# A change to a kernel

A Trainium2 kernel in raw Bass. Each change is traced through the code before it is run; then its result is given, and at the end why.

## The inputs

From the reference program:

~~~python
kernel_name = 'mk_macaron_d1_jaxref_r8_6f883d'
~~~

The reference program's inputs, by name, type and shape:

~~~text
L0_attn_x: float32 [8, 512, 128]
L0_attn_W_dq: float32 [64, 128]
L0_attn_W_uq: float32 [128, 64]
L0_attn_W_dkv: float32 [64, 128]
L0_attn_W_uk: float32 [128, 64]
L0_attn_W_uv: float32 [128, 64]
L0_attn_W_o: float32 [128, 128]
L0_ffn_wqkv: float32 [2, 128, 1536]
L0_ffn_q_scale: float32 [2, 64]
L0_ffn_k_scale: float32 [2, 64]
L0_ffn_wo: float32 [2, 512, 128]
L0_ffn_ln_g: float32 [2, 128]
L0_ffn_ln_b: float32 [2, 128]
L0_ffn_w1: float32 [2, 128, 682]
L0_ffn_b1: float32 [2, 682]
L0_ffn_w2: float32 [2, 341, 128]
L0_ffn_b2: float32 [2, 128]
~~~

## The kernel

This version passes the check below. Parts that the changes do not touch are left out, as marked.

~~~python
from contextlib import ExitStack
import numpy as np
import concourse.bass as bass
from concourse import mybir
F32 = mybir.dt.float32
BF16 = mybir.dt.bfloat16
ALU = mybir.AluOpType
ACT = mybir.ActivationFunctionType
AX_X = mybir.AxisListType.X
P = 128
W = 64
NH, DH = 8, 64
NG, DG = 16, 8
EPS = 1e-5
BIG = -1e30
LG = 4
def shape_constants(T):
    half = np.arange(0, DH, 2, dtype=np.float32)
    inv = (1.0 / np.float32(10000.0) ** (half / np.float32(DH))).astype(np.float32)
    t = np.arange(T, dtype=np.float32)
    f = t[:, None] * inv[None, :]
    base = ((half + np.float32(0.4 * DH)) / np.float32(1.4 * DH)).astype(np.float32)
# ... lines 23 to 35 left out
def macaron(nc, x, W_dq, W_uq, W_dkv, W_uk, W_uv, W_o, wqkv, q_scale, k_scale, wo, ln_g, ln_b,
            w1, b1, w2, b2, consts, out):
    B, T, C = x.shape
    DEPTH, HID = w2.shape[0], w2.shape[1]
    NT = T // P
    NB = 2
    NS = NB * NT
    QL = W_dq.shape[0]
    HC = -(-HID // 3)
    HCS = [HC, HC, HID - 2 * HC]
    CH = NH * DH // P
    top = ExitStack()
    with top:
        stack = [top]
        phase = [0]
        def sb(name, shape, dt=F32):
            return stack[-1].enter_context(nc.sbuf_tensor(f"{name}_{phase[0]}", shape, dt))
        def sem(name):
            return stack[-1].enter_context(nc.semaphore(f"{name}_{phase[0]}"))
        BK = [top.enter_context(nc.psum_tensor(f"bank{i}", [P, 512], F32)) for i in range(8)]
        ROPE = NT * 4 * DH
        cst = sb("cst", [P, ROPE + 4 * P + NG])
        ident = cst[:, ROPE + 3 * P:ROPE + 4 * P]
# ... lines 59 to 63 left out
        wo_s = sb("wo_s", [P, DEPTH, CH, P])
        w1_s = sb("w1_s", [P, DEPTH, 2 * HID])
# ... lines 66 to 76 left out
        X = sb("X", [P, NS, P])
        U = sb("U", [P, NS, P])
# ... lines 79 to 81 left out
        def end_phase(sems):
            for s in sems:
                nc.sync.sem_clear(s)
            nc.all_engine_barrier()
            phase[0] += 1
        with ExitStack() as scope:
# ... lines 88 to 96 left out
            LOADS = [0]
            with nc.Block() as block:
                @block.sync
                def _(sp):
                    def load(dst, src):
                        sp.dma_start(dst, src).then_inc(loaded, 16)
                        LOADS[0] += 16
# ... lines 104 to 121 left out
                NL = LOADS[0]
                @block.gpsimd
                def _(pool):
                    nc.gpsimd.memset(meanw[:, :], 1.0 / C).then_inc(preset, 1)
                    nc.gpsimd.memset(ones[:, :], 1.0).then_inc(preset, 1)
                    nc.gpsimd.memset(mhalf[:, :], -0.5).then_inc(preset, 1)
# ... lines 128 to 183 left out
        def norm_phase(first, it):
            with ExitStack() as scope:
                stack.append(scope)
                x_in = sem("x_in"); var_ok = sem("var_ok"); rstd_ok = sem("rstd_ok"); st = sem("st"); done = sem("done")
                with nc.Block() as block:
                    @block.sync
                    def _(sp):
                        if first:
                            for b in range(NB):
                                sp.dma_start(X[:, b * NT:(b + 1) * NT, :],
                                             x[it * NB + b].rearrange("(t p) c -> p t c", p=P)).then_inc(x_in, 16)
                    @block.gpsimd
                    def _(pool):
                        pool.wait_ge(var_ok, 1)
                        nc.gpsimd.tensor_tensor(rstd[:, :], rstd[:, :], mhalf[:, 0:NS], ALU.pow).then_inc(rstd_ok, 1)
                    @block.vector
                    def _(dve):
# ... lines 201 to 204 left out
                        for s in range(NS):
                            dve.wait_ge(st, s + 1)
                            nc.vector.bn_aggr(mv[:, s, :], stats[:, s, :]).then_inc(st, 1)
                        dve.wait_ge(st, 2 * NS)
                        nc.vector.tensor_scalar(rstd[:, :], mv[:, :, 1], EPS, None, ALU.add).then_inc(var_ok, 1)
                        dve.wait_ge(rstd_ok, 1)
                        for s in range(NS):
                            nc.vector.tensor_scalar(U[:, s, :], X[:, s, :], mv[:, s, 0:1], rstd[:, s:s + 1],
                                                    ALU.subtract, ALU.mult).then_inc(done, 1)
                stack.pop()
                end_phase([x_in, var_ok, rstd_ok, st, done])
        def ffn_phase():
            with ExitStack() as scope:
                stack.append(scope)
                HT = sb("HT", [P, NB, T + 1])
                HT2 = sb("HT2", [P, NB, T + 1])
                RA = sb("RA", [P, 2, 2, NH, DH])
                RB = sb("RB", [P, 2, NH, DH])
                SQ = sb("SQ", [P, 2 * NH, DH])
                SS = sb("SS", [P, 2 * NH])
                RN = sb("RN", [P, 2, 2 * NH])
                QZ = sb("QZ", [P, NH, P])
                KT = sb("KT", [P, CH, NB, W + T])
                VB = sb("VB", [P, NB, NT, NH, DH + 1])
                VA = sb("VA", [P, NB, NT, NH, DH + 1])
                PR = sb("PR", [P, NH, P])
                PT = sb("PT", [P, NH, P])
                NMX = sb("NMX", [P, NH])
                RS = sb("RS", [P, NH])
                ON = sb("ON", [P, NH, DH])
                OT = sb("OT", [P, CH, P])
                U2 = sb("U2", [P, 2, P])
                U2B = sb("U2B", [P, 2, P])
                DT = sb("DT", [P, P]); SQ2 = sb("SQ2", [P, P]); DG_ = sb("DG_", [P, P]); HN = sb("HN", [P, P])
                VE = sb("VE", [P, 1]); RV = sb("RV", [P, 1])
                GL = sb("GL", [HC, 3, P]); GLU = sb("GLU", [HC, 3, P])
                S = {n: sem(n) for n in (
# ... lines 242 to 245 left out
                NU = DEPTH * NS
                STEPS = range(NU + 5)
                def unit(n):
                    s = n % NS
                    return n // NS, s // NT, s % NT, s
                def live(n):
                    return 0 <= n < NU
                with nc.Block() as block:
                    @block.tensor
                    def _(pe):
                        readers = [None] * 8
                        def claim(k, name, count):
                            if readers[k]:
                                pe.wait_ge(*readers[k])
                            readers[k] = (S[name], count)
                        pe.wait_ge(S["preset"], 6)
                        for n in STEPS:
                            a, b, c, d, e = n, n - 2, n - 3, n - 4, n - 5
                            if live(b):
                                for g, name, read in ((0, "qT_in", "qz_ok"), (1, "kT_in", "kt_ok")):
                                    pe.wait_ge(S["rot_ok"], 2 * b + 1 + g)
                                    claim(3 + g, read, b + 1)
                                    for j in range(CH):
                                        last = pe.transpose(BK[3 + g][:, j * P:(j + 1) * P],
                                                            RA[:, b % 2, g, 2 * j:2 * j + 2, :], ident)
                                    last.then_inc(S[name], 1)
                            if live(e):
                                pe.wait_ge(S["dg_ok"], e + 1)
                                claim(6, "hn_ok", e + 1)
                                nc.tensor.matmul(BK[6][:, 0:P], ones[:, :], DG_[:, :],
                                                 start=True, stop=True).then_inc(S["bc_in"], 1)
                            if live(a):
                                if a >= NS:
                                    pe.wait_ge(S["u3_ok"], a - NS + 1)
                                claim(5, "ht_ok", a + 1)
                                pe.transpose(BK[5][:, 0:P], U[:, unit(a)[3], :], ident).then_inc(S["uT_in"], 1)
                            if live(c):
                                l, bb, t, s = unit(c)
                                pe.wait_ge(S["pt0_ok"], c + 1)
                                pe.wait_ge(S["pt1_ok"], c + 1)
                                pe.wait_ge(S["va_ok"], c + 1)
                                claim(7, "on_ok", 2 * c + 1)
                                claim(2, "on_ok", 2 * c + 2)
                                for h in range(NH):
                                    for w in range(2):
                                        V = (VA, VB)[w]
                                        o = (h % 4) * (DH + 1)
                                        last = nc.tensor.matmul(
                                            BK[(7, 2)[h // 4]][w * W:(w + 1) * W, o:o + DH + 1],
                                            PT[:, h, w * W:(w + 1) * W], V[:, bb, t, h, :], start=True, stop=True)
                                last.then_inc(S["o_in"], 1)
                            if live(e):
                                l, bb, t, s = unit(e)
                                pe.wait_ge(S["hn_ok"], e + 1)
                                for g, k, name, read in ((1, 1, "w1g_in", "gl_ok"), (0, 0, "w1a_in", "glu_ok")):
                                    claim(k, read, e + 1)
                                    for j in range(3):
                                        o = g * HID + j * HC
                                        last = nc.tensor.matmul(BK[k][0:HCS[j], j * P:(j + 1) * P],
                                                                w1_s[:, l, o:o + HCS[j]], HN[:, :],
                                                                start=True, stop=True)
                                    last.then_inc(S[name], 1)
                            if live(d):
                                pe.wait_ge(S["u2_ok"], d + 1)
                                claim(6, "ht2_ok", d + 1)
                                pe.transpose(BK[6][:, 0:P], U2[:, d % 2, :], ident).then_inc(S["u2T_in"], 1)
                            if live(b):
                                l, bb, t, s = unit(b)
                                pe.wait_ge(S["qz_ok"], b + 1)
                                pe.wait_ge(S["kt_ok"], b + 1)
                                claim(5, "p_ok", b + 1)
                                claim(3, "p_ok", b + 1)
# ... lines 318 to 323 left out
                                        k0 = (2 * t + w) * W
                                        last = nc.tensor.matmul(
                                            BK[(5, 3)[h // 4]][w * W:(w + 1) * W, (h % 4) * P:(h % 4 + 1) * P],
                                            QZ[:, h, w * W:(w + 1) * W], KT[:, h // 2, bb, k0:k0 + 2 * W],
                                            start=False, stop=True, skip_group_check=True)
                                last.then_inc(S["s_in"], 1)
                            if live(d):
                                l, bb, t, s = unit(d)
                                pe.wait_ge(S["ht2_ok"], d + 1)
                                claim(6, "dt_ok", d + 1)
                                nc.tensor.matmul(BK[6][:, 0:P], meanw[:, :], HT2[:, bb, t * P:(t + 1) * P],
                                                 start=True, stop=True).then_inc(S["mean_in"], 1)
                            if live(a):
                                l, bb, t, s = unit(a)
                                pe.wait_ge(S["ht_ok"], a + 1)
                                for k, name, read in ((2, "v_in", "vb_ok"), (1, "k_in", "kmul"), (0, "q_in", "sq_ok")):
                                    claim(k, read, a + 1)
                                    nc.tensor.matmul(BK[k][:, :], HT[:, bb, t * P:(t + 1) * P],
                                                     wqkv_s[:, l, k * 512:(k + 1) * 512],
                                                     start=True, stop=True).then_inc(S[name], 1)
                            if live(c):
                                pe.wait_ge(S["on_ok"], 2 * c + 2)
                                claim(4, "ot_ok", c + 1)
                                for j in range(CH):
                                    last = pe.transpose(BK[4][:, j * P:(j + 1) * P], ON[:, 2 * j:2 * j + 2, :], ident)
                                last.then_inc(S["ot_in"], 1)
                            if live(d):
                                pe.wait_ge(S["sq2_ok"], d + 1)
                                claim(6, "ve_ok", d + 1)
                                nc.tensor.matmul(BK[6][:, 0:1], SQ2[:, :], meanw[:, 0:1],
                                                 start=True, stop=True).then_inc(S["var_in"], 1)
                            if live(e):
                                l, bb, t, s = unit(e)
                                pe.wait_ge(S["glu_ok"], e + 1)
                                claim(6, "u3_ok", e + 1)
                                for j in range(3):
                                    last = nc.tensor.matmul(BK[6][:, 0:P], GLU[0:HCS[j], j, :], w2_s[0:HCS[j], l, j, :],
                                                            start=(j == 0), stop=(j == 2))
                                last.then_inc(S["w2_in"], 1)
                            if live(c):
                                l, bb, t, s = unit(c)
                                pe.wait_ge(S["ot_ok"], c + 1)
                                claim(7, "u2_ok", c + 1)
                                for j in range(CH):
                                    last = nc.tensor.matmul(BK[7][:, 0:P], OT[:, j, :], wo_s[:, l, j, :],
                                                            start=(j == 0), stop=(j == CH - 1))
                                last.then_inc(S["wo_in"], 1)
                            if live(b):
                                pe.wait_ge(S["p_ok"], b + 1)
                                for g, k in ((0, 4), (1, 0)):
                                    claim(k, f"pt{g}_ok", b + 1)
                                    for h in range(4):
                                        last = pe.transpose(BK[k][:, h * P:(h + 1) * P], PR[:, 4 * g + h, :], ident)
                                    last.then_inc(S[f"pt{g}_in"], 1)
                    @block.scalar
                    def _(act):
                        act.wait_ge(S["preset"], 6)
                        for n in STEPS:
                            a, b, c, d, e = n, n - 2, n - 3, n - 4, n - 5
                            if live(b):
                                act.wait_ge(S["qT_in"], b + 1)
                                if b >= 1:
                                    act.wait_ge(S["s_in"], b)
                                for hf in range(2):
                                    src = BK[3][hf * W:(hf + 1) * W, :].rearrange("p (c q) -> p c q", c=CH)
                                    last = nc.scalar.activation(QZ[hf * W:(hf + 1) * W, hf::2, :], src, ACT.Copy)
                                last.then_inc(S["qz_ok"], 1)
                            if live(e):
                                l, bb, t, s = unit(e)
                                act.wait_ge(S["w1g_in"], e + 1)
                                if e >= 1:
                                    act.wait_ge(S["glu_ok"], e)
                                for j in range(3):
                                    last = nc.scalar.activation(GL[0:HCS[j], j, :], BK[1][0:HCS[j], j * P:(j + 1) * P],
                                                                ACT.Gelu, bias=b1_s[0:HCS[j], l, 1, j:j + 1])
                                last.then_inc(S["gl_ok"], 1)
                            if live(b):
                                act.wait_ge(S["nmx_ok"], b + 1)
                                for h in range(NH):
                                    last = nc.scalar.activation(PR[:, h, :], BK[(5, 3)[h // 4]][:, (h % 4) * P:(h % 4 + 1) * P],
                                                                ACT.Exp, bias=NMX[:, h:h + 1], scale=8.0)
                                last.then_inc(S["p_ok"], 1)
                            if live(a):
                                l, bb, t, s = unit(a)
                                act.wait_ge(S["v_in"], a + 1)
                                nc.scalar.activation(VB[:, bb, t, :, 0:DH],
                                                     BK[2][:, :].rearrange("p (h d) -> p h d", h=NH),
                                                     ACT.Copy).then_inc(S["vb_ok"], 1)
                                act.wait_ge(S["k_in"], a + 1)
                                if a >= 1:
                                    act.wait_ge(S["ss_ok"], a)
                                nc.scalar.activation(SQ[:, NH:2 * NH, :], BK[1][:, :].rearrange("p (h d) -> p h d", h=NH),
                                                     ACT.Square).then_inc(S["ksq"], 1)
                                act.wait_ge(S["qmul"], a + 1)
                                nc.scalar.activation(SQ[:, 0:NH, :], BK[0][:, :].rearrange("p (h d) -> p h d", h=NH),
                                                     ACT.Square).then_inc(S["sq_ok"], 1)
                            if live(c):
                                act.wait_ge(S["ot_in"], c + 1)
                                nc.scalar.activation(OT[:, :, :], BK[4][:, :].rearrange("p (c q) -> p c q", c=CH),
                                                     ACT.Copy).then_inc(S["ot_ok"], 1)
                            if live(b):
                                act.wait_ge(S["pt1_in"], b + 1)
                                nc.scalar.activation(PT[:, 4:8, :], BK[0][:, :].rearrange("p (h q) -> p h q", h=4),
                                                     ACT.Copy).then_inc(S["pt1_ok"], 1)
                    @block.vector
                    def _(dve):
                        chain = [0]
                        def link(ins):
                            chain[0] += 1
                            ins.then_inc(S["dch"], 1)
                            dve.wait_ge(S["dch"], chain[0])
                        def rotary(a, g):
# ... lines 436 to 447 left out
                            nc.vector.tensor_tensor(
                                RB[:, g, :, :].rearrange("p h (z d) -> p h z d", z=2), rot,
                                tab.unsqueeze(1).to_broadcast([P, NH, 2, DH // 2]),
                                ALU.mult).then_inc(S[("qmul", "kmul")[g]], 1)
                        def shifted(m, src, dst, inn, okk):
                            l, bb, t, s = unit(m)
                            dve.wait_ge(S[inn], m + 1)
                            nc.vector.tensor_copy(dst[0:W, bb, t * P:(t + 1) * P], BK[src][0:W, 0:P])
                            nc.vector.tensor_copy(dst[W:P, bb, t * P + 1:(t + 1) * P + 1],
                                                  BK[src][W:P, 0:P]).then_inc(S[okk], 1)
                        nc.vector.memset(HT[W:P, :, 0:1], 0.0).then_inc(S["preset"], 1)
                        nc.vector.memset(HT2[W:P, :, 0:1], 0.0).then_inc(S["preset"], 1)
                        nc.vector.memset(VB[:, :, :, :, DH:DH + 1], 1.0).then_inc(S["preset"], 1)
                        nc.vector.memset(KT[:, :, :, 0:W], 0.0).then_inc(S["preset"], 1)
                        nc.vector.memset(VA[0:W, :, 0, :, :], 0.0)
                        nc.vector.memset(QZ[0:W, 1::2, :], 0.0).then_inc(S["preset"], 1)
                        nc.vector.memset(QZ[W:P, 0::2, :], 0.0).then_inc(S["preset"], 1)
                        dve.wait_ge(S["preset"], 6)
                        for n in STEPS:
                            a, b, c, d, e = n, n - 2, n - 3, n - 4, n - 5
                            if live(b):
                                l, bb, t, s = unit(b)
                                dve.wait_ge(S["kT_in"], b + 1)
                                nc.vector.tensor_copy(KT[:, :, bb, W + t * P:W + (t + 1) * P],
                                                      BK[4][:, :].rearrange("p (c q) -> p c q", c=CH)).then_inc(S["kt_ok"], 1)
                            if live(e):
                                dve.wait_ge(S["bc_in"], e + 1)
                                nc.vector.tensor_tensor(HN[:, :], BK[6][:, 0:P], DT[:, :], ALU.mult).then_inc(S["hn_ok"], 1)
                            if live(a):
                                shifted(a, 5, HT, "uT_in", "ht_ok")
                            if live(c):
                                dve.wait_ge(S["o_in"], c + 1)
                                if c >= 1:
                                    dve.wait_ge(S["ot_in"], c)
                                for g, k in ((0, 7), (1, 2)):
                                    O = BK[k][:, 0:4 * (DH + 1)].rearrange("p (h d) -> p h d", h=4)
                                    link(nc.vector.reciprocal(RS[:, 4 * g:4 * g + 4], O[:, :, DH]))
                                    nc.vector.tensor_tensor(ON[:, 4 * g:4 * g + 4, :], O[:, :, 0:DH],
                                                            RS[:, 4 * g:4 * g + 4].unsqueeze(2).to_broadcast([P, 4, DH]),
                                                            ALU.mult).then_inc(S["on_ok"], 1)
                            if live(d):
                                shifted(d, 6, HT2, "u2T_in", "ht2_ok")
                            if live(e):
                                l, bb, t, s = unit(e)
                                dve.wait_ge(S["w1a_in"], e + 1)
                                dve.wait_ge(S["gl_ok"], e + 1)
                                if e >= 1:
                                    dve.wait_ge(S["w2_in"], e)
                                for j in range(3):
                                    h_ = HCS[j]
                                    last = nc.vector.scalar_tensor_tensor(
                                        out=GLU[0:h_, j, :], in0=BK[0][0:h_, j * P:(j + 1) * P],
                                        scalar=b1_s[0:h_, l, 0, j:j + 1], in1=GL[0:h_, j, :], op0=ALU.add, op1=ALU.mult)
                                last.then_inc(S["glu_ok"], 1)
                            if live(b):
                                dve.wait_ge(S["s_in"], b + 1)
# ... lines 504 to 506 left out
                                link(last)
                                nc.vector.tensor_scalar(NMX[:, :], NMX[:, :], -8.0, None, ALU.mult).then_inc(S["nmx_ok"], 1)
                            if live(d):
                                l, bb, t, s = unit(d)
                                dve.wait_ge(S["mean_in"], d + 1)
                                nc.vector.scalar_tensor_tensor(
                                    out=DT[:, :], in0=BK[6][:, 0:P], scalar=-1.0, in1=HT2[:, bb, t * P:(t + 1) * P],
                                    op0=ALU.mult, op1=ALU.add).then_inc(S["dt_ok"], 1)
                                dve.wait_ge(S["dt_ok"], d + 1)
                                nc.vector.tensor_tensor(SQ2[:, :], DT[:, :], DT[:, :], ALU.mult).then_inc(S["sq2_ok"], 1)
                            if live(a):
                                rotary(a, 0)
                            if live(d):
                                dve.wait_ge(S["var_in"], d + 1)
                                nc.vector.tensor_scalar(VE[:, :], BK[6][:, 0:1], EPS, None, ALU.add).then_inc(S["ve_ok"], 1)
                            if live(a):
                                rotary(a, 1)
                            if live(a):
                                dve.wait_ge(S["sq_ok"], a + 1)
                                if a >= 1:
                                    dve.wait_ge(S["rn_ok"], a)
                                link(nc.vector.tensor_reduce(SS[:, :], SQ[:, :, :], AX_X, ALU.add))
                                nc.vector.tensor_scalar(SS[:, :], SS[:, :], 1e-24, None, ALU.max).then_inc(S["ss_ok"], 1)
                            if live(a):
                                l, bb, t, s = unit(a)
                                dve.wait_ge(S["vb_ok"], a + 1)
                                if t < NT - 1:
                                    nc.vector.tensor_copy(VA[0:W, bb, t + 1, :, :], VB[W:P, bb, t, :, :])
                                nc.vector.tensor_copy(VA[W:P, bb, t, :, :], VB[0:W, bb, t, :, :]).then_inc(S["va_ok"], 1)
                            if live(e):
                                l, bb, t, s = unit(e)
                                dve.wait_ge(S["w2_in"], e + 1)
                                dve.wait_ge(S["u2b_ok"], e + 1)
                                nc.vector.tensor_tensor(U[:, s, :], BK[6][:, 0:P], U2B[:, e % 2, :],
                                                        ALU.add).then_inc(S["u3_ok"], 1)
                            if live(c):
                                l, bb, t, s = unit(c)
                                dve.wait_ge(S["wo_in"], c + 1)
                                nc.vector.tensor_tensor(U2[:, c % 2, :], BK[7][:, 0:P], U[:, s, :], ALU.add).then_inc(S["u2_ok"], 1)
                            if live(e) and unit(e)[0] == DEPTH - 1:
                                s = unit(e)[3]
                                dve.wait_ge(S["u3_ok"], e + 1)
                                nc.vector.scalar_tensor_tensor(out=X[:, s, :], in0=U[:, s, :], scalar=0.5,
                                                               in1=X[:, s, :], op0=ALU.mult, op1=ALU.add)
                            if live(b):
                                dve.wait_ge(S["pt0_in"], b + 1)
                                nc.vector.tensor_copy(PT[:, 0:4, :], BK[4][:, :].rearrange("p (h q) -> p h q", h=4)).then_inc(S["pt0_ok"], 1)
                            if live(d):
                                dve.wait_ge(S["rv_ok"], d + 1)
                                nc.vector.tensor_scalar(DG_[:, :], ident, RV[:, 0:1], None, ALU.mult).then_inc(S["dg_ok"], 1)
                    @block.gpsimd
                    def _(pool):
                        for n in STEPS:
                            a, b, c, d, e = n, n - 2, n - 3, n - 4, n - 5
                            if live(a):
                                for g in range(2):
                                    pool.wait_ge(S[("qmul", "kmul")[g]], a + 1)
                                    nc.gpsimd.tensor_tensor(RA[:, a % 2, g, :, :], RA[:, a % 2, g, :, :], RB[:, g, :, :],
                                                            ALU.add).then_inc(S["sum_ok"], 1)
                            if live(d):
                                pool.wait_ge(S["ve_ok"], d + 1)
                                if d >= 1:
                                    pool.wait_ge(S["dg_ok"], d)
                                nc.gpsimd.tensor_tensor(RV[:, :], VE[:, :], mhalf[:, 0:1], ALU.pow).then_inc(S["rv_ok"], 1)
                            if live(a):
                                pool.wait_ge(S["ss_ok"], a + 1)
                                nc.gpsimd.tensor_tensor(RN[:, a % 2, :], SS[:, :], mhalf[:, 0:2 * NH], ALU.pow).then_inc(S["rn_ok"], 1)
                                pool.wait_ge(S["rn_ok"], a + 1)
                                pool.wait_ge(S["sum_ok"], 2 * a + 2)
                                for g in range(2):
                                    nc.gpsimd.tensor_tensor(RA[:, a % 2, g, :, :], RA[:, a % 2, g, :, :],
                                                            RN[:, a % 2, g * NH:(g + 1) * NH].unsqueeze(2).to_broadcast([P, NH, DH]),
                                                            ALU.mult).then_inc(S["rot_ok"], 1)
                            if live(c):
                                l, bb, t, s = unit(c)
                                pool.wait_ge(S["u2_ok"], c + 1)
                                nc.gpsimd.tensor_tensor(U2B[:, c % 2, :], U2[:, c % 2, :], b2_s[:, l, :], ALU.add).then_inc(S["u2b_ok"], 1)
                stack.pop()
                end_phase(list(S.values()))
        def mla_phase():
            with ExitStack() as scope:
                stack.append(scope)
                XT = sb("XT", [P, T]); QT = sb("QT", [P, T]); KL = sb("KL", [P, T])
                QZL = sb("QZL", [P, NG, T])
                VL = sb("VL", [P, NT, NG, 32])
                PL = sb("PL", [P, 3, T])
                PTL = sb("PTL", [P, 2, LG, NT, T])
                OTL = sb("OTL", [P, T])
                RL = sb("RL", [P, NT, LG])
                Y = sb("Y", [P, NT, LG, DG])
                NM = sb("NM", [P, 4])
                S = {n: sem(n) for n in (
                    "preset xt_in xt_ok q_in k_in v_in qt_ok kl_ok vl_ok qz_ok s_in nm_ok p_ok pt_in pt_ok o_in "
                    "ot_ok y_in y_ok pv_done dch").split()}
                NM_UNITS = NG * NT
                SCALE = float(DG) ** -0.5
                GROUPS = NG // LG
                PER = NT * LG
                def munit(m):
                    g, r = divmod(m, PER)
                    i, hh = divmod(r, LG)
                    return g, i, hh, g * LG + hh
                def evac(eng, ops, S, bb, M0, k):
# ... lines 610 to 618 left out
                    if k % 2:
                        ops.activation(dst, src, ACT.Copy).then_inc(S["pt_ok"], 1)
                    else:
                        ops.tensor_copy(dst, src).then_inc(S["pt_ok"], 1)
                with nc.Block() as block:
                    @block.tensor
                    def _(pe):
                        pe.wait_ge(S["preset"], 1)
                        for bb in range(NB):
# ... lines 628 to 635 left out
                            if bb:
                                pe.wait_ge(S["p_ok"], M0)
                            nc.tensor.matmul(BK[0][:, :], Wq_s[:, :], XT[:, :], start=True, stop=True).then_inc(S["q_in"], 1)
                            nc.tensor.matmul(BK[1][:, :], Wk_s[:, :], XT[:, :], start=True, stop=True).then_inc(S["k_in"], 1)
                            for t in range(NT):
                                last = nc.tensor.matmul(BK[2][:, t * P:(t + 1) * P], XT[:, t * P:(t + 1) * P], Wv_s[:, :],
# ... lines 642 to 646 left out
                            for m in range(NM_UNITS + 8):
                                if m < NM_UNITS:
                                    g, i, hh, h = munit(m)
                                    mm_ = M0 + m
                                    if i == 0:
                                        pe.wait_ge(S["qz_ok"], bb * NG + h + 1)
                                    if m >= 4:
                                        pe.wait_ge(S["p_ok"], mm_ - 3)
                                    bk = BK[mm_ % 4]
                                    N = (i + 1) * P
                                    nc.tensor.matmul(bk[:, 0:N], QZL[:, h, i * P:(i + 1) * P], KL[:, 0:N],
                                                     start=True, stop=False, skip_group_check=True)
                                    nc.tensor.matmul(bk[:, i * P:N], identb[:, :], maskb[:, 2, :],
                                                     start=False, stop=True, skip_group_check=True).then_inc(S["s_in"], 1)
                                if 2 <= m < NM_UNITS + 2:
                                    k = m - 2
# ... lines 663 to 695 left out
                    def _(act):
                        act.wait_ge(S["preset"], 1)
                        for bb in range(NB):
# ... lines 699 to 702 left out
                            for m in range(NM_UNITS + 8):
                                if m < NM_UNITS:
                                    g, i, hh, h = munit(m)
                                    mm_ = M0 + m
                                    N = (i + 1) * P
# ... lines 708 to 716 left out
                    def _(dve):
                        chain = [0]
                        def link(ins):
                            chain[0] += 1
                            ins.then_inc(S["dch"], 1)
                            dve.wait_ge(S["dch"], chain[0])
# ... lines 723 to 725 left out
                        for bb in range(NB):
# ... lines 727 to 737 left out
                            for m in range(NM_UNITS + 8):
                                if m < NM_UNITS:
                                    g, i, hh, h = munit(m)
                                    mm_ = M0 + m
                                    N = (i + 1) * P
# ... lines 743 to 757 left out
                                    nc.vector.tensor_copy(OTL[:, :], BK[6][:, :]).then_inc(S["ot_ok"], 1)
                                k = m - 7
                                if k >= 0 and k % PER == PER - 1:
# ... lines 761 to 763 left out
                                    O = BK[7][:, :].rearrange("p (t h d) -> p t h d", t=NT, h=LG)
# ... lines 765 to 783 left out
                def _(sp):
                    for b in range(NB):
                        sp.dma_start(out[it * NB + b].rearrange("(t p) c -> p t c", p=P),
                                     X[:, b * NT:(b + 1) * NT, :]).then_inc(stored, 16)
                    sp.wait_ge(stored, 16 * NB)
            end_phase([stored])
_INS = ["L0_attn_x", "L0_attn_W_dq", "L0_attn_W_uq", "L0_attn_W_dkv", "L0_attn_W_uk", "L0_attn_W_uv", "L0_attn_W_o",
        "L0_ffn_wqkv", "L0_ffn_q_scale", "L0_ffn_k_scale", "L0_ffn_wo", "L0_ffn_ln_g", "L0_ffn_ln_b", "L0_ffn_w1",
        "L0_ffn_b1", "L0_ffn_w2", "L0_ffn_b2"]
def kernel(**inputs):
# ... lines 794 to 799 left out
    for name in _INS:
        a = _np.ascontiguousarray(inputs[name])
        arrays[f"in_{name}"] = a
        args.append(nc.dram_tensor(f"in_{name}", a.shape, _mybir.dt.from_np(a.dtype), kind="ExternalInput").ap())
# ... lines 804 to 806 left out
    args.append(nc.dram_tensor("shape_constants", c.shape, F32, kind="ExternalInput").ap())
    args.append(nc.dram_tensor("out_0", shape, F32, kind="ExternalOutput").ap())
# ... lines 809 to 812 left out
~~~

## The check

Each version is built for the chip and then run in the instruction-level simulator with its race detector on. The run must end, and the outputs must be finite and agree with the reference within bounds. A version can fail by a data race, a semaphore race, a deadlock, NaN or inf, wrong values, a read of memory that it has not written, or a refusal by the build. The simulator fills memory that was never written with NaN and refuses most reads of bytes that still belong to an earlier tile. The race detector takes semaphore waits and drains, with what follows from them, as order. Queue order serves between TensorE's matmuls and transposes, except in the row-tile case below; on another engine it does not order a compute instruction's write after an earlier compute instruction's read, whatever the distance. It also counts as data races, when nothing orders them, two engines on one PSUM bank and 32-partition quadrant, reads included; two matmuls from different row tiles of one tiling mode into one bank and quadrant; and two Pool instructions in which different Q7 cores both read or both write the same 16 partitions, the cores being counted from each operand's start partition. A wait on an engine's compute instruction covers its earlier compute instructions. Most reads of SBUF or PSUM bytes last written under another tensor's name are refused, padding included.

## Change 1, to the kernel above

~~~diff
--- before.py
+++ after.py
@@ -258,27 +258,41 @@
                             if readers[k]:
                                 pe.wait_ge(*readers[k])
                             readers[k] = (S[name], count)
+                        def turn(b, g):
+                            pe.wait_ge(S["rot_ok"], 2 * b + 1 + g)
+                            claim(3 + g, ("qz_ok", "kt_ok")[g], b + 1)
+                            for j in range(CH):
+                                last = pe.transpose(BK[3 + g][:, j * P:(j + 1) * P],
+                                                    RA[:, b % 2, g, 2 * j:2 * j + 2, :], ident)
+                            last.then_inc(S[("qT_in", "kT_in")[g]], 1)
                         pe.wait_ge(S["preset"], 6)
                         for n in STEPS:
                             a, b, c, d, e = n, n - 2, n - 3, n - 4, n - 5
                             if live(b):
-                                for g, name, read in ((0, "qT_in", "qz_ok"), (1, "kT_in", "kt_ok")):
-                                    pe.wait_ge(S["rot_ok"], 2 * b + 1 + g)
-                                    claim(3 + g, read, b + 1)
-                                    for j in range(CH):
-                                        last = pe.transpose(BK[3 + g][:, j * P:(j + 1) * P],
-                                                            RA[:, b % 2, g, 2 * j:2 * j + 2, :], ident)
-                                    last.then_inc(S[name], 1)
+                                turn(b, 0)
+                            if live(a):
+                                if a >= NS:
+                                    pe.wait_ge(S["u3_ok"], a - NS + 1)
+                                claim(5, "ht_ok", a + 1)
+                                pe.transpose(BK[5][:, 0:P], U[:, unit(a)[3], :], ident).then_inc(S["uT_in"], 1)
                             if live(e):
                                 pe.wait_ge(S["dg_ok"], e + 1)
                                 claim(6, "hn_ok", e + 1)
                                 nc.tensor.matmul(BK[6][:, 0:P], ones[:, :], DG_[:, :],
                                                  start=True, stop=True).then_inc(S["bc_in"], 1)
-                            if live(a):
-                                if a >= NS:
-                                    pe.wait_ge(S["u3_ok"], a - NS + 1)
-                                claim(5, "ht_ok", a + 1)
-                                pe.transpose(BK[5][:, 0:P], U[:, unit(a)[3], :], ident).then_inc(S["uT_in"], 1)
+                            if live(e):
+                                l, bb, t, s = unit(e)
+                                pe.wait_ge(S["hn_ok"], e + 1)
+                                for g, k, name, read in ((1, 1, "w1g_in", "gl_ok"), (0, 0, "w1a_in", "glu_ok")):
+                                    claim(k, read, e + 1)
+                                    for j in range(3):
+                                        o = g * HID + j * HC
+                                        last = nc.tensor.matmul(BK[k][0:HCS[j], j * P:(j + 1) * P],
+                                                                w1_s[:, l, o:o + HCS[j]], HN[:, :],
+                                                                start=True, stop=True)
+                                    last.then_inc(S[name], 1)
+                            if live(b):
+                                turn(b, 1)
                             if live(c):
                                 l, bb, t, s = unit(c)
                                 pe.wait_ge(S["pt0_ok"], c + 1)
@@ -294,17 +308,6 @@
                                             BK[(7, 2)[h // 4]][w * W:(w + 1) * W, o:o + DH + 1],
                                             PT[:, h, w * W:(w + 1) * W], V[:, bb, t, h, :], start=True, stop=True)
                                 last.then_inc(S["o_in"], 1)
-                            if live(e):
-                                l, bb, t, s = unit(e)
-                                pe.wait_ge(S["hn_ok"], e + 1)
-                                for g, k, name, read in ((1, 1, "w1g_in", "gl_ok"), (0, 0, "w1a_in", "glu_ok")):
-                                    claim(k, read, e + 1)
-                                    for j in range(3):
-                                        o = g * HID + j * HC
-                                        last = nc.tensor.matmul(BK[k][0:HCS[j], j * P:(j + 1) * P],
-                                                                w1_s[:, l, o:o + HCS[j]], HN[:, :],
-                                                                start=True, stop=True)
-                                    last.then_inc(S[name], 1)
                             if live(d):
                                 pe.wait_ge(S["u2_ok"], d + 1)
                                 claim(6, "ht2_ok", d + 1)
@@ -327,6 +330,12 @@
                                             QZ[:, h, w * W:(w + 1) * W], KT[:, h // 2, bb, k0:k0 + 2 * W],
                                             start=False, stop=True, skip_group_check=True)
                                 last.then_inc(S["s_in"], 1)
+                            if live(c):
+                                pe.wait_ge(S["on_ok"], 2 * c + 2)
+                                claim(4, "ot_ok", c + 1)
+                                for j in range(CH):
+                                    last = pe.transpose(BK[4][:, j * P:(j + 1) * P], ON[:, 2 * j:2 * j + 2, :], ident)
+                                last.then_inc(S["ot_in"], 1)
                             if live(d):
                                 l, bb, t, s = unit(d)
                                 pe.wait_ge(S["ht2_ok"], d + 1)
@@ -341,17 +350,19 @@
                                     nc.tensor.matmul(BK[k][:, :], HT[:, bb, t * P:(t + 1) * P],
                                                      wqkv_s[:, l, k * 512:(k + 1) * 512],
                                                      start=True, stop=True).then_inc(S[name], 1)
-                            if live(c):
-                                pe.wait_ge(S["on_ok"], 2 * c + 2)
-                                claim(4, "ot_ok", c + 1)
-                                for j in range(CH):
-                                    last = pe.transpose(BK[4][:, j * P:(j + 1) * P], ON[:, 2 * j:2 * j + 2, :], ident)
-                                last.then_inc(S["ot_in"], 1)
                             if live(d):
                                 pe.wait_ge(S["sq2_ok"], d + 1)
                                 claim(6, "ve_ok", d + 1)
                                 nc.tensor.matmul(BK[6][:, 0:1], SQ2[:, :], meanw[:, 0:1],
                                                  start=True, stop=True).then_inc(S["var_in"], 1)
+                            if live(c):
+                                l, bb, t, s = unit(c)
+                                pe.wait_ge(S["ot_ok"], c + 1)
+                                claim(7, "u2_ok", c + 1)
+                                for j in range(CH):
+                                    last = nc.tensor.matmul(BK[7][:, 0:P], OT[:, j, :], wo_s[:, l, j, :],
+                                                            start=(j == 0), stop=(j == CH - 1))
+                                last.then_inc(S["wo_in"], 1)
                             if live(e):
                                 l, bb, t, s = unit(e)
                                 pe.wait_ge(S["glu_ok"], e + 1)
@@ -360,14 +371,6 @@
                                     last = nc.tensor.matmul(BK[6][:, 0:P], GLU[0:HCS[j], j, :], w2_s[0:HCS[j], l, j, :],
                                                             start=(j == 0), stop=(j == 2))
                                 last.then_inc(S["w2_in"], 1)
-                            if live(c):
-                                l, bb, t, s = unit(c)
-                                pe.wait_ge(S["ot_ok"], c + 1)
-                                claim(7, "u2_ok", c + 1)
-                                for j in range(CH):
-                                    last = nc.tensor.matmul(BK[7][:, 0:P], OT[:, j, :], wo_s[:, l, j, :],
-                                                            start=(j == 0), stop=(j == CH - 1))
-                                last.then_inc(S["wo_in"], 1)
                             if live(b):
                                 pe.wait_ge(S["p_ok"], b + 1)
                                 for g, k in ((0, 4), (1, 0)):
@@ -397,6 +400,10 @@
                                     last = nc.scalar.activation(GL[0:HCS[j], j, :], BK[1][0:HCS[j], j * P:(j + 1) * P],
                                                                 ACT.Gelu, bias=b1_s[0:HCS[j], l, 1, j:j + 1])
                                 last.then_inc(S["gl_ok"], 1)
+                            if live(c):
+                                act.wait_ge(S["ot_in"], c + 1)
+                                nc.scalar.activation(OT[:, :, :], BK[4][:, :].rearrange("p (c q) -> p c q", c=CH),
+                                                     ACT.Copy).then_inc(S["ot_ok"], 1)
                             if live(b):
                                 act.wait_ge(S["nmx_ok"], b + 1)
                                 for h in range(NH):
@@ -417,10 +424,6 @@
                                 act.wait_ge(S["qmul"], a + 1)
                                 nc.scalar.activation(SQ[:, 0:NH, :], BK[0][:, :].rearrange("p (h d) -> p h d", h=NH),
                                                      ACT.Square).then_inc(S["sq_ok"], 1)
-                            if live(c):
-                                act.wait_ge(S["ot_in"], c + 1)
-                                nc.scalar.activation(OT[:, :, :], BK[4][:, :].rearrange("p (c q) -> p c q", c=CH),
-                                                     ACT.Copy).then_inc(S["ot_ok"], 1)
                             if live(b):
                                 act.wait_ge(S["pt1_in"], b + 1)
                                 nc.scalar.activation(PT[:, 4:8, :], BK[0][:, :].rearrange("p (h q) -> p h q", h=4),
@@ -465,16 +468,16 @@
                         dve.wait_ge(S["preset"], 6)
                         for n in STEPS:
                             a, b, c, d, e = n, n - 2, n - 3, n - 4, n - 5
+                            if live(a):
+                                shifted(a, 5, HT, "uT_in", "ht_ok")
+                            if live(e):
+                                dve.wait_ge(S["bc_in"], e + 1)
+                                nc.vector.tensor_tensor(HN[:, :], BK[6][:, 0:P], DT[:, :], ALU.mult).then_inc(S["hn_ok"], 1)
                             if live(b):
                                 l, bb, t, s = unit(b)
                                 dve.wait_ge(S["kT_in"], b + 1)
                                 nc.vector.tensor_copy(KT[:, :, bb, W + t * P:W + (t + 1) * P],
                                                       BK[4][:, :].rearrange("p (c q) -> p c q", c=CH)).then_inc(S["kt_ok"], 1)
-                            if live(e):
-                                dve.wait_ge(S["bc_in"], e + 1)
-                                nc.vector.tensor_tensor(HN[:, :], BK[6][:, 0:P], DT[:, :], ALU.mult).then_inc(S["hn_ok"], 1)
-                            if live(a):
-                                shifted(a, 5, HT, "uT_in", "ht_ok")
                             if live(c):
                                 dve.wait_ge(S["o_in"], c + 1)
                                 if c >= 1:
@@ -527,6 +530,10 @@
                                     dve.wait_ge(S["rn_ok"], a)
                                 link(nc.vector.tensor_reduce(SS[:, :], SQ[:, :, :], AX_X, ALU.add))
                                 nc.vector.tensor_scalar(SS[:, :], SS[:, :], 1e-24, None, ALU.max).then_inc(S["ss_ok"], 1)
+                            if live(c):
+                                l, bb, t, s = unit(c)
+                                dve.wait_ge(S["wo_in"], c + 1)
+                                nc.vector.tensor_tensor(U2[:, c % 2, :], BK[7][:, 0:P], U[:, s, :], ALU.add).then_inc(S["u2_ok"], 1)
                             if live(a):
                                 l, bb, t, s = unit(a)
                                 dve.wait_ge(S["vb_ok"], a + 1)
@@ -539,10 +546,6 @@
                                 dve.wait_ge(S["u2b_ok"], e + 1)
                                 nc.vector.tensor_tensor(U[:, s, :], BK[6][:, 0:P], U2B[:, e % 2, :],
                                                         ALU.add).then_inc(S["u3_ok"], 1)
-                            if live(c):
-                                l, bb, t, s = unit(c)
-                                dve.wait_ge(S["wo_in"], c + 1)
-                                nc.vector.tensor_tensor(U2[:, c % 2, :], BK[7][:, 0:P], U[:, s, :], ALU.add).then_inc(S["u2_ok"], 1)
                             if live(e) and unit(e)[0] == DEPTH - 1:
                                 s = unit(e)[3]
                                 dve.wait_ge(S["u3_ok"], e + 1)
@@ -580,6 +583,8 @@
                             if live(c):
                                 l, bb, t, s = unit(c)
                                 pool.wait_ge(S["u2_ok"], c + 1)
+                                if c >= 2:
+                                    pool.wait_ge(S["u3_ok"], c - 1)
                                 nc.gpsimd.tensor_tensor(U2B[:, c % 2, :], U2[:, c % 2, :], b2_s[:, l, :], ALU.add).then_inc(S["u2b_ok"], 1)
                 stack.pop()
                 end_phase(list(S.values()))
~~~

### Trace

1. The diff, hunk by hunk.
 - PE: a helper `turn(b, g)` holds the `qT_in`/`kT_in` transposes (banks 3 and 4). The new head order is `turn(b,0)`, uT (bank 5), bc (bank 6), w1 (banks 1, 0), `turn(b,1)`, then PV.
 - PE: w1 leaves its place after PV.
 - PE: the ON transposes (bank 4, `ot_in`) move up from after qkv to after the scores.
 - PE: wo (bank 7, `wo_in`) goes before w2 (bank 6) instead of after.
 - ACT: the OT copy (`ot_ok`) moves from after the squares to before Exp.
 - DVE: head order becomes HT shift, HN, KT.
 - DVE: the U2 write (`u2_ok`) moves ahead of the VA copies and the U update.
 - Pool: a new wait `u3_ok >= c - 1` precedes the U2B write when c >= 2.

2. Sizes. `BK[0][:, :]` takes a [P, T] product in the other phase, so T = 512, NT = 4, NS = 8. No operand, shape or allocation is new. In step n: a = n, b = n-2, c = n-3, d = n-4, e = n-5.

3. Does the new order deadlock in a middle step, say n = 10 (a=10, b=8, c=7, d=6, e=5)?
 - PE `turn(8,0)` needs `rot_ok >= 17` (Pool, step 8) and bank 3's last reader `p_ok >= 8` (step 9).
 - uT needs `u3_ok >= 3`; five are done after step 9. Bank 5 needs `p_ok >= 8`.
 - DVE's first wait, `uT_in >= 11`, is then met.
 - bc needs `dg_ok >= 6` (DVE's end of step 9) and bank 6's `u3_ok >= 5`. HN follows.
 - w1 needs `hn_ok >= 6`, bank 1 `kmul >= 10`, bank 0 `pt1_ok >= 8`, the last two from step 9.
 - `turn(8,1)` needs `rot_ok >= 18` and bank 4's `pt0_ok >= 8`. DVE then copies KT.
 The head resolves without circularity.

4. Rest of step 10.
 - PV needs `pt0_ok`, `pt1_ok`, `va_ok >= 8`, bank 7's `u2_ok >= 7` and bank 2's `vb_ok >= 10`, all from step 9 or before. DVE writes ON after `ot_in >= 7`, also old.
 - u2T needs `u2_ok >= 7`; DVE shifts HT2.
 - ACT makes QZ, then GL after `w1g_in >= 6`; DVE makes GLU.
 - Scores need `qz_ok`, `kt_ok >= 9`, bank 5's `ht_ok >= 11` and bank 3's `qz_ok >= 9`.
 - The ON transposes need `on_ok >= 16` and bank 4's `kt_ok >= 9`. Neither depends on Exp, so ACT's `ot_in >= 8` in front of Exp can be met.
 - DVE computes NMX after `s_in >= 9`; ACT runs Exp.
 - mean, qkv (banks 2, 1, 0 with `on_ok`, `gl_ok`, `glu_ok`) and var follow. The unseen part of `rotary` keeps its place among the same neighbours.
 - wo needs `ot_ok >= 8` and bank 7's `on_ok >= 15`. DVE's earlier `wo_in >= 8` depends only on these.
 - w2 needs `glu_ok >= 6` and bank 6's `ve_ok >= 7`; PR transposes need `p_ok`, bank 4's `ot_ok >= 8`, bank 0's `sq_ok >= 11`.
 No cycle appears.

5. Does Pool's new wait block something? At n = 10 it wants `u3_ok >= 6`, from the U update of e = 5. That update needs `w2_in >= 6` and `u2b_ok >= 6`, the latter from Pool's step 8. DVE's later `rv_ok >= 7` comes from an earlier Pool instruction of the same step. First use: n = 5, c = 2, `u3_ok >= 1`, from e = 0. Last: c = NU-1 wants NU-2, which exist. It is satisfiable each time.

6. Is the Pool wait enough for U2B? Unit c overwrites slot c%2, last read by DVE's `nc.vector.tensor_tensor(U[:, s, :], BK[6][:, 0:P], U2B[:, e % 2, :]` for unit c-2. That instruction raises `u3_ok` to c-1, exactly the awaited value.

7. Does the earlier U2 write overrun Pool's read? Formerly `dve.wait_ge(S["u2b_ok"], e + 1)` stood ahead of `U2[:, c % 2, :]` and covered Pool's read of unit c-2; it now follows. Take n = 5, c = 2, slot 0. Pool read U2 of unit 0 at step 3. In step 4 Pool issued RV for d = 0, raising `rv_ok` to 1, and DVE ended step 4 with `dve.wait_ge(S["rv_ok"], d + 1)`, that is 1. A wait on an engine's compute instruction covers its earlier compute instructions, so the read is done. In general the step n-1 wait is for unit n-5, live exactly when unit c-2 is, drain steps included. PE's read of that slot, at step n-1, is covered by DVE's `u2T_in`.

8. Bank 1 now takes w1g before PV's waits on ACT. The claim names only `kmul`; ACT also reads bank 1 for `ksq`. Is that read finished? PE's PR transposes at step n-1 claimed bank 0 after `sq_ok >= n`, and ACT issues that square after the `ksq` one. With e live, b was live at n-1 wherever a was. Hence the read is ordered before w1g, without the hidden part of `rotary`.

9. Bank 4 runs kT, ON, PR, with readers DVE, ACT, DVE: claims `pt0_ok` before kT, `kt_ok` before ON, `ot_ok` before PR. Bank 6 still runs bc, u2T, mean, var, w2, each behind its reader; DVE consumes in that order. Bank 7: PV, ON reader, wo, U2 reader, next PV with `u2_ok`.

10. RA: `rotary` for a writes slot a%2, the slot `turn(a-2, 1)` reads. DVE waits `kT_in >= b + 1` for KT before `rotary`; that also covers the earlier qT transposes. DT: HN reads it; the next DT write follows `w1a_in >= e + 1`, which PE raised after `hn_ok`.

11. OT: the earlier ACT write could meet wo's read for c-1. `ot_in >= c + 1` is raised by PE after that wo, and its wait covers it. ON is rewritten after `ot_in >= c`. PR's writer follows `nmx_ok`, and ACT already awaited `pt1_in` of the previous unit. HT and KT slots are reused only a layer later, with unit b-1's KT window ending at column W + tP, where b's write starts.

12. U: U2 reads slot s of unit c while the update writes slot s of unit e, two apart of eight. DVE's own earlier read of U for e is complete through `u2_ok`, PE's u2T and `u2T_in`. Values do not change, since each tensor's producer and unit indices stay put.

13. The riskiest access is the U2 write ahead of its old `u2b_ok` wait; the previous step's `rv_ok` wait closes it. U2B is closed by the new `u3_ok` wait. No semaphore gains a second incrementing engine. Forecast: the version should pass.

Verdict before the run: it passes the check (chance of passing: 93 in 100).

### Result

The version passed the check.

## Why change 1 passed

A near version failed with a data race:

~~~text
RaceCondition: Single-core race (core 0)
WRITE(U2B_2) without proper synchronization with prior op READ(U2B_2) which is DVE instruction #171, but this WRITE is only synchronized with DVE instructions through #168.
Prior Instruction I-2797 : DVE TensorTensor wait:S[u2b_ok_2]>=1 out=[dt.float32@U_0_set:[[1024, 128], [1, 128]]] in=[dt.float32@bank6_set:[[512, 128], [1, 128]], dt.float32@U2B_2_set:[[256, 128], [1, 128]]] op=AluOpType.add  update:S[u3_ok_2]++1
[cut]
~~~

From that version to this one:

~~~diff
--- before.py
+++ after.py
@@ -584,4 +584,6 @@
                                 l, bb, t, s = unit(c)
                                 pool.wait_ge(S["u2_ok"], c + 1)
+                                if c >= 2:
+                                    pool.wait_ge(S["u3_ok"], c - 1)
                                 nc.gpsimd.tensor_tensor(U2B[:, c % 2, :], U2[:, c % 2, :], b2_s[:, l, :], ALU.add).then_inc(S["u2b_ok"], 1)
                 stack.pop()
~~~

The weakest place is `U2B`, which has two slots. Pool writes slot `c % 2` for unit c, while DVE reads the same slot for unit e = c-2 in the same step, in `nc.vector.tensor_tensor(U[:, s, :], BK[6][:, 0:P], U2B[:, e % 2, :]`. In the kernel before the change that read stood before the `U2` write, so Pool's `pool.wait_ge(S["u2_ok"], c + 1)` also covered it. The rule, stated with the check, is that a wait on an engine's compute instruction covers its earlier compute instructions.

The change moves the `U2` write ahead of the VA copies and the `U` update, so `u2_ok` no longer covers the read. The added `pool.wait_ge(S["u3_ok"], c - 1)` does, because the update for e = c-2 raises `u3_ok` to exactly c-1.

The near version lacks only that wait. Its message names the read as DVE #171. The output tensor `U_0` (`U`, allocated in phase 0) marks it as the `U` update, and the wait `S[u2b_ok_2]>=1`, which is `e + 1`, gives e = 0. The unsynchronised write is likely that of c = 2 in step 5. Cover through #168 fits the code: the `U2` add, two VA copies, then the update, #168 to #171.

The mirror hazard, `U2` being rewritten while Pool still reads it, is closed by the previous step's `rv_ok` wait.

The trace in hindsight. The forecast was right. Step 6 decided it: unit c's `U2B` write waits for `u3_ok` of c-1, the value raised by the read of unit c-2. It did not spell out that the old `u2_ok` wait had covered this read; the near version's message shows only that it no longer does, with cover ending at #168. Step 7 closed the other half, `U2` itself, through `rv_ok`. Steps 4 and 8 touch the partly hidden `rotary`; step 4 rests on its unseen waits keeping their neighbours, while step 8 argues around it through `sq_ok`. The pass settles for the simulator the open doubts over deadlock in the new order, bank 1 reuse and bank 4 reuse. It settles nothing about the chip.

To carry over. When an instruction that raises a semaphore is moved ahead of others on its engine, list every wait on that semaphore and check which reads between the old and new place it used to cover, above all reads of a double-buffered slot that the waiting engine rewrites.
